# A change to a kernel

A Trainium2 kernel in raw Bass. Each change is traced through the code before it is run; then its result is given, and at the end why.

## The inputs

From the reference program:

~~~python
kernel_name = 'mk_seq_postln_d2_jaxref_r8_36e66a'
~~~

The reference program's inputs, by name, type and shape:

~~~text
L0_attn_x: float32 [4, 512, 512]
L0_attn_Wqkv: float32 [512, 384]
L0_attn_bqkv: float32 [384]
L0_attn_Wo: float32 [128, 512]
L0_attn_bo: float32 [512]
L0_ffn_gate_w: float32 [2048, 512]
L0_ffn_gate_scale: float32 [2048, 1]
L0_ffn_up_w: float32 [2048, 512]
L0_ffn_up_scale: float32 [2048, 1]
L0_ffn_down_w: float32 [512, 2048]
L0_ffn_down_scale: float32 [512, 1]
L1_attn_Wqkv: float32 [512, 384]
L1_attn_bqkv: float32 [384]
L1_attn_Wo: float32 [128, 512]
L1_attn_bo: float32 [512]
L1_ffn_w1: float32 [1376, 512]
L1_ffn_w2: float32 [1376, 512]
L1_ffn_w3: float32 [512, 1376]
~~~

## The kernel

This version passes the check below. Parts that the changes do not touch are left out, as marked.

~~~python
from contextlib import ExitStack
import numpy as np
import concourse.bass as bass
from concourse import mybir
F32 = mybir.dt.float32
F16 = mybir.dt.float16
BF16 = mybir.dt.bfloat16
F8 = mybir.dt.float8e4
I32 = mybir.dt.int32
ALU = mybir.AluOpType
ACT = mybir.ActivationFunctionType
AX = mybir.AxisListType
RMAX = bass.bass_isa.ReduceOp.max
P = 128
B, SEQ, H = 4, 512, 512
D = H // 4
KT = H // P
TT = SEQ // P
# ... lines 19 to 21 left out
NT1 = -(-F1 // P)
# ... lines 23 to 25 left out
BLK = 64
STRIPE = NT1 * P
SBLK = STRIPE // BLK
NSTR = 2 * KT * NT1 * P // STRIPE
PAIR = 2 * F1
PBLK = PAIR // BLK
# ... lines 32 to 39 left out
                0.33791524171829224, 0.44070982933044434, 0.5626170039176941,
                0.7229568362236023, 1.0], np.float32)
BOUNDS = (NF4[:-1] + NF4[1:]) * np.float32(0.5)
# ... lines 43 to 52 stand in the diff
        def sb(name, shape, dt=F32):
            return ctx.enter_context(nc.sbuf_tensor(name, shape, dt))
        def sem(name):
            return ctx.enter_context(nc.semaphore(name))
# ... lines 57 to 59 left out
        x_nat = sb("x_nat", [P, B * TT * H])
# ... lines 61 to 64 left out
        reg_n = sb("reg_n", [P, 5632 + 2048])
        sring = sb("sring", [P, 2, SEQ])
        wqkv = sb("wqkv", [P, 1536])
# ... lines 68 to 80 left out
        tmp16 = sb("tmp16", [P, 26])
# ... lines 82 to 93 left out
        rp2 = sb("rp2", [P, 24])
        rinvp2 = sb("rinvp2", [P, 24])
        fac = sb("fac", [P, 12])
# ... lines 97 to 102 left out
        xs = view(reg_t, 10240, 2048)
# ... lines 104 to 113 left out
        nraw = view(reg_n, 0, STRIPE)
        nacc = view(reg_n, 1408, STRIPE)
        nrel = [view(reg_n, 2816 + 704 * i, 704, BF16) for i in range(2)]
# ... lines 117 to 122 left out
        wq_h = view(wqkv, 0, 768, F16)
        wq_l = view(wqkv, 768, 768, F16)
        def attn_bufs(reg, at):
            return dict(qT=view(reg, at, 512), kT=view(reg, at + 512, 512), v=view(reg, at + 1024, 512),
                        oT=view(reg, at + 1536, 512),
# ... lines 128 to 133 stand in the diff
        bufs = [attn_bufs(reg_a, 0), attn_bufs(reg_t, 5632)]
        def tq3_bank(i, part):
            return ((y_ps, bank[0:4])[i // 4])[(2 * i + part) % 4]
        bank = [ctx.enter_context(nc.psum_tensor(f"bank{i}", [P, 512], F32)) for i in range(8)]
        bank16 = [t[:, :].bitcast(F16) for t in bank]
        q_ps, k_ps, v_ps, o_ps = bank[0], bank[1], bank[2], bank[3]
        roll = bank[4:8]
        g_ps, u_ps = bank[0:2], bank[2:4]
        y_ps = bank[4:8]
# ... lines 143 to 146 left out
        s_xn = [sem(f"s_xn{i}") for i in range(B)]
        s_raw = [sem("s_raw0"), sem("s_raw1")]
# ... lines 149 to 154 stand in the diff
        a_sum = sem("a_sum")
        a_neg = sem("a_neg")
# ... lines 157 to 161 left out
        v_rc = sem("v_rc")
        v_diag = sem("v_diag")
        v_sc1 = sem("v_sc1")
        v_init = sem("v_init")
        t_misc = sem("t_misc")
        v_misc = sem("v_misc")
        class AttnSems:
            def __init__(self, tag):
                self.q_mm = sem(tag + "_q_mm")
                self.k_mm = sem(tag + "_k_mm")
                self.v_mm = sem(tag + "_v_mm")
# ... lines 173 to 176 left out
                self.xt_mm = sem(tag + "_xt_mm")
# ... lines 178 to 185 left out
                self.xb = sem(tag + "_xb")
                self.y_rd = sem(tag + "_y_rd")
                self.ln = sem(tag + "_ln")
                self.xhi = sem(tag + "_xhi")
                self.xlo = sem(tag + "_xlo")
        class FfnSems:
            def __init__(self, tag):
# ... lines 193 to 195 left out
                self.xt_mm = sem(tag + "_xt_mm")
# ... lines 197 to 201 left out
                self.y_rd = sem(tag + "_y_rd")
                self.ln = sem(tag + "_ln")
                self.xb = sem(tag + "_xb")
                self.xcp = sem(tag + "_xcp")
                self.xhi = sem(tag + "_xhi")
                self.xlo = sem(tag + "_xlo")
        class QuantSems:
            def __init__(self, tag):
                self.xn = sem(tag + "_xn")
                self.rel = sem(tag + "_rel")
# ... lines 212 to 218 left out
        at = [AttnSems(f"a{l}") for l in range(2)]
        ff = [FfnSems(f"f{l}") for l in range(2)]
# ... lines 221 to 228 stand in the diff
            return sum(stream[i][0] == stream[n][0] for i in range(n + 1))
        w3_part = [(t, half, half * SBLK, SBLK if half == 0 else PBLK - SBLK) for t in range(2) for half in range(2)]
        def chunk_src(kind, m, c):
            if kind == "amax":
                return io["w12n"][4 * m + c], STRIPE
            return io["tern"][m][c], 2048
# ... lines 235 to 242 left out
        def _(sp):
            sp.dma_start(wqkv[:, :].rearrange("p (k f) -> p k f", k=KT), io["wqkv"][0]).then_inc(s_w0, 16)
            sp.dma_start(bcol[:, :, :], io["bcol"]).then_inc(s_const, 16)
            sp.dma_start(bv_bc[:, 0, :], io["bv"][0]).then_inc(s_const, 16)
            sp.dma_start(bv_bc[:, 1, :], io["bv"][1]).then_inc(s_const, 16)
            sp.dma_start(bo_bc[:, :], io["bo"][0]).then_inc(s_const, 16)
            sp.dma_start(wo[:, :], io["wo"][0]).then_inc(s_w0, 16)
            sp.dma_start(g_sc[:, :], io["gsc"]).then_inc(s_const, 16)
            sp.dma_start(u_sc[:, :], io["usc"]).then_inc(s_const, 16)
            sp.dma_start(sc_bc[:, :], io["dsc"]).then_inc(s_const, 16)
# ... lines 253 to 256 left out
            for n, (kind, m, c) in enumerate(stream):
                if n >= 2:
                    sp.wait_ge(chunk_user(n - 2), used_count(n - 2))
# ... lines 260 to 263 left out
                sp.dma_start(dst, src).then_inc(s_raw[n % 2], 16)
                if n in (8, 12, 16):
                    load_x(n // 4 - 1)
                if n == 10:
                    sp.dma_start(wraw1, io["wqkv1"]).then_inc(s_wraw1, 16)
            sp.wait_ge(at[0].y_mm, B * TT)
            sp.dma_start(wo[:, :], io["wo"][1]).then_inc(s_w1, 16)
            sp.wait_ge(at[0].xb, B * TT)
            sp.dma_start(bo_bc[:, :], io["bo"][1]).then_inc(s_w1, 16)
            def load_stripe(s):
                src = io["w12n"][s] if isinstance(s, int) else \
                    io["w12n"][bass.ds(s, 1), :, :].rearrange("a p f -> p (a f)")
                sp.dma_start(nraw, src).then_inc(s_nraw, 16)
            def copy_x(b):
                sp.wait_ge(ff[0].ln, b + 1)
                o = b * (TT * H)
                dst = x_nat[:, o:o + TT * H] if isinstance(b, int) else x_nat[:, bass.ds(o, TT * H)]
                sp.dma_start(dst, xs).then_inc(ff[0].xcp, 16)
            n_last = len(stream) - 1
            sp.wait_ge(v_raw, used_count(n_last))
            load_stripe(0)
            sp.wait_ge(nf.rel, NB)
            load_stripe(1)
            with sp.Fori(1, B) as b:
                sp.wait_ge(nf.rel, b * (2 * NB))
                load_stripe(b * 2)
                copy_x(b - 1)
                sp.wait_ge(nf.rel, b * (2 * NB) + NB)
                load_stripe(b * 2 + 1)
            def load_w3(c, dst, done):
                t, _, b0, nb = w3_part[c]
                sp.dma_start(dst[:, 0:nb * BLK], io["w3n"][t][:, b0 * BLK:(b0 + nb) * BLK]).then_inc(done, 16)
            sp.wait_ge(nf.rel, NSTR * NB)
            load_w3(2, am3[0], s_am3[0])
            sp.wait_ge(nf.dq, NSTR)
            load_w3(1, am3[1], s_am3[1])
            copy_x(B - 1)
            sp.wait_ge(v_am3, 2)
# ... lines 302 to 309 stand in the diff
                             x_nat[:, bass.ds(b * (TT * H), TT * H)].rearrange("p (t f) -> p t f", t=TT)
                             ).then_inc(s_out, 16)
            sp.wait_ge(s_out, 16 * B)
        @block.gpsimd
        def _(pool):
# ... lines 315 to 321 left out
            pool.wait_ge(v_init, 1)
            pool.partition_all_reduce(fac[:, 1:2], fac[:, 0:1], P, RMAX).then_inc(p_red, 1)
            def add_bo(l, b):
                a = at[l]
                for t in range(TT):
                    v = x_nat[:, (b * TT + t) * H:(b * TT + t + 1) * H]
                    pool.tensor_tensor(v, v, bo_bc[:, :], ALU.add).then_inc(a.xb, 1)
# ... lines 329 to 333 left out
            pool.partition_all_reduce(fac[:, 5:6], fac[:, 4:5], P, RMAX).then_inc(p_red, 1)
# ... lines 335 to 339 left out
            def norm_stripe(s):
                pool.wait_ge(s_nraw, 16 * (s + 1))
                v = nraw.rearrange("p (b c) -> p b c", c=BLK)
                r = rc[:, bass.ds(s * SBLK, SBLK)].unsqueeze(2).to_broadcast([P, SBLK, BLK])
                pool.tensor_tensor(v, v, r, ALU.mult).then_inc(nf.xn, 1)
            def add_x(b):
                f = ff[0]
                pool.wait_ge(f.y_rd, 4 * b + 4)
                for t in range(TT):
                    off = (b * TT + t) * H
                    xn = x_nat[:, bass.ds(off, H)] if not isinstance(b, int) else x_nat[:, off:off + H]
# ... lines 351 to 361 stand in the diff
                    if j == 1 and not first:
                        add_x(b - 1)
# ... lines 364 to 367 left out
            pool.wait_ge(v_init, 4)
            pool.partition_all_reduce(fac[:, 9:10], fac[:, 8:9], P, RMAX).then_inc(p_red, 1)
            def norm_w3(c):
                t, half, b0, nb = w3_part[c]
# ... lines 372 to 403 stand in the diff
        @block.scalar
        def _(act):
# ... lines 406 to 408 left out
            act.wait_ge(v_init, 2)
# ... lines 410 to 415 left out
            def compare(m, c):
# ... lines 417 to 422 left out
                act.drain()
                act.activation(below[i % 2], below[i % 2], ACT.Exp, scale=-BIG).then_inc(a_neg, 1)
            def q_evac(l, b):
# ... lines 426 to 428 left out
                act.activation(u["qT"], q_ps[:, :], ACT.Identity, bias=bqs[:, l:l + 1], scale=sc).then_inc(a.q_sb, 1)
            def x_hi(a, kt, src, b):
                act.activation(xh[:, kt, bass.ds(b * SEQ, SEQ)] if not isinstance(b, int) else
                               xh[:, kt, b * SEQ:(b + 1) * SEQ], src[:, :], ACT.Copy, scale=XSCALE).then_inc(a.xhi, 1)
            def attention(l):
                a, u = at[l], bufs[l]
                q_evac(l, 0)
                if l == 0:
                    act.wait_ge(a.v_mm, 1)
                    load_xT(1)
                    sum_abs(0)
                for b in range(B):
# ... lines 441 to 453 left out
                    if l == 1 and b == 0:
                        act.wait_ge(ff[0].xcp, 16 * B)
                    for kt in (0, 2):
                        act.wait_ge(a.t_mm, 4 * b + kt + 1)
                        act.activation(u["pT"][:, kt, :], roll[kt][:, :], ACT.Copy).then_inc(a.pt_a, 1)
                    if l == 0 and b + 2 < B:
                        act.wait_ge(a.v_mm, b + 2)
                        load_xT(b + 2)
                    act.wait_ge(a.o_mm, b + 1)
                    act.activation(u["oT"], o_ps[:, :], ACT.Copy).then_inc(a.o_sb, 1)
                    if b >= 1:
# ... lines 465 to 470 stand in the diff
                        for c in range(1, 4):
# ... lines 472 to 477 stand in the diff
            def relus_w3(c, k0, n):
                w = w3_part[c][3] * BLK
                for k in range(k0, k0 + n):
                    if k == 0:
                        act.wait_ge(n3.xn, c + 1)
# ... lines 483 to 489 stand in the diff
                relus_w3(0, k0, SHARE_A[b][i])
            def w3_hi(c):
                t, half, b0, nb = w3_part[c]
                w = nb * BLK
                act.wait_ge(n3.dq, c + 1)
                if half == 0:
                    wait(act, n3.tq_mm, 8 * t)
                act.activation(n3h[:, half * STRIPE:half * STRIPE + w], nacc[:, 0:w], ACT.Copy).then_inc(n3.hi, 1)
            def w3_tq_hi(i):
                t, r, s0, ns = tq3_groups[i]
                act.wait_ge(n3.tq_mm, 2 * i + 1)
                act.activation(w3h[:, s0:s0 + ns, (2 * t + r) * P:(2 * t + r + 1) * P],
                               tq3_bank(i, 0)[:, :].bitcast(F16)[:, 0:ns * P].rearrange(
                                   "p (s f) -> p s f", f=P), ACT.Copy).then_inc(n3.tq_a, 1)
            def ffn0():
# ... lines 505 to 512 left out
                def body(b, first):
                    for j in range(NT0):
                        n = b * NT0 + j
                        half = int(j >= SPLIT)
                        s = 2 * b + half
                        act.wait_ge(f.g_mm, n + 1)
# ... lines 519 to 526 stand in the diff
                            if not (first and half == 0 and k < 2):
                                act.wait_ge(nf.stt, m - 1)
                            act.activation(nrel[(k + half) % 2], nraw, ACT.Relu, scale=BIG,
                                           bias=-BIG * float(BOUNDS[k])).then_inc(nf.rel, 1)
# ... lines 531 to 536 stand in the diff
                            wait(act, f.tq_mm, 4 * sd if not (first and j == SPLIT) else 0)
                            act.activation(nhi, nacc, ACT.Copy).then_inc(nf.hi, 1)
                        if j == 2 and not first:
# ... lines 540 to 542 left out
                        if j == 6 and not first:
                            for kt, pb in enumerate((g_ps[1], u_ps[1], g_ps[0], u_ps[0])):
                                act.wait_ge(f.xt_mm, 4 * (b - 1) + kt + 1)
                                x_hi(f, kt, pb, b - 1)
                body(0, True)
                with act.Fori(1, B) as b:
                    body(b, False)
                act.wait_ge(nf.dq, NSTR)
# ... lines 551 to 559 stand in the diff
                    for j in range(NT1):
                        n = b * NT1 + j
                        act.wait_ge(f.g_mm, n + 1)
                        if not first or j >= 2:
                            act.wait_ge(f.lo, n - 1 if j else n)
                        act.activation(sring[:, j % 2, :], g_ps[j % 2][:, :], ACT.Silu,
# ... lines 566 to 578 stand in the diff
                    if first:
                        relus_w3(2, sum(SHARE_F[1]), NB - sum(SHARE_F[1]))
                        w3_hi(2)
                        relus_w3(3, 0, NB)
                        w3_hi(3)
# ... lines 584 to 593 left out
        def _(pe):
# ... lines 595 to 600 left out
            def project_qk(l, b):
# ... lines 602 to 604 left out
                else:
                    pe.wait_ge(ff[0].xlo, 4 * (b + 1))
# ... lines 607 to 617 left out
            def project_v(l, b):
# ... lines 619 to 629 left out
                m.then_inc(a.v_mm, 1)
            def transpose_x(src, done, banks, kts):
                for kt in kts:
                    for t in range(TT):
                        m = pe.transpose(banks[kt][:, t * P:(t + 1) * P], src[:, t * H + kt * P:t * H + (kt + 1) * P],
                                         idf[:, :])
                    m.then_inc(done, 1)
            def attention(l):
                a, u = at[l], bufs[l]
                project_qk(l, 0)
                project_v(l, 0)
                for b in range(B):
# ... lines 642 to 648 stand in the diff
                                  stop=True).then_inc(a.s_mm, 1)
                    if b + 1 < B:
# ... lines 651 to 678 left out
                                      start=(kt == 0), stop=(kt == KT - 1))
                    m.then_inc(a.o_mm, 1)
# ... lines 681 to 694 stand in the diff
                    pe.wait_ge(f.lo, n + 1)
                    pe.ldweights(hring[:, j % 4, 0:P], tile_position=(0, 0))
                    pe.wait_ge(v_tern, 12)
                    for part, ring in enumerate((hring, lring)):
                        for t in range(TT):
                            m = pe.matmul(y_ps[t][:, :], ring[:, j % 4, t * P:(t + 1) * P], td[:, j, :],
# ... lines 701 to 713 left out
                def body(b, first):
                    c0 = b * SEQ
                    for j in range(NT0):
                        n = b * NT0 + j
                        if j == 0:
                            pe.wait_ge(at[0].xlo, 4 * (b + 1))
                            pe.wait_ge(v_tern, 8)
                        for ps, w, mm, used, tqs, k in ((g_ps[j % 2], tg, f.g_mm, f.silu, nf.tq_a, 0),
# ... lines 722 to 728 left out
                            if j in (7, 8) and not first:
                                pe.wait_ge(f.xlo, 4 * (b - 1) + 2 * (j - 7) + k + 1)
                            i = 0
                            for kt in range(KT):
                                for x in (xh, xl):
                                    xv = x[:, kt, bass.ds(c0, SEQ)] if not first else x[:, kt, 0:SEQ]
                                    m = pe.matmul(ps[:, :], w[:, kt, j * P:(j + 1) * P], xv,
# ... lines 736 to 741 stand in the diff
                                    pe.wait_ge(at[0].xlo, 4 * B)
                                else:
                                    pe.wait_ge(f.y_rd, 4 * b)
# ... lines 745 to 749 left out
                        if j == 6 and not first:
                            pe.wait_ge(f.ln, b)
                            for kt, (pb, used, d) in enumerate(((g_ps[1], f.silu, 0), (u_ps[1], f.h, 0),
                                                                (g_ps[0], f.silu, 1), (u_ps[0], f.h, 1))):
                                pe.wait_ge(used, n + d)
                                transpose_x(xs, f.xt_mm, {kt: pb}, [kt])
                body(0, True)
                with pe.Fori(1, B) as b:
                    body(b, False)
# ... lines 759 to 766 stand in the diff
                    c0 = b * SEQ
                    for j in range(NT1):
                        n = b * NT1 + j
                        if j == 0:
                            pe.wait_ge(at[1].xlo, 4 * (b + 1))
                        for ps, s0, mm, used in ((g_ps[j % 2], 0, f.g_mm, f.silu),
                                                 (u_ps[j % 2], KT * NT1, f.u_mm, f.h)):
# ... lines 774 to 776 left out
                            for kt in range(KT):
                                for w, x in ((w12h, xh), (w12h, xl), (w12l, xh)):
                                    xv = x[:, kt, bass.ds(c0, SEQ)] if not first else x[:, kt, 0:SEQ]
                                    m = pe.matmul(ps[:, :], w[:, s0 + KT * j + kt, :], xv,
# ... lines 781 to 786 stand in the diff
                        if first and j == 8:
                            transpose_w3((2, 3))
                    if first:
                        for half in range(2):
                            if half:
                                pe.wait_ge(f.silu, NT1)
                                pe.wait_ge(f.h, NT1)
                                transpose_w3(range(4, 8))
                            for used in (n3.tq_a, n3.tq_d):
                                pe.wait_ge(used, 4 * (half + 1))
                            down(b, half * 2 * P, 2 * P, half)
                    else:
                        pe.wait_ge(f.y_rd, 4 * b)
                        down(b, 0, H, 1)
                def down(b, c0, w, last):
                    for j in range(NT1):
                        rows = P if j < NT1 - 1 else LASTROWS
                        pe.wait_ge(f.lo, b * NT1 + j + 1)
# ... lines 805 to 811 left out
                def transpose_w3(groups):
                    for i in groups:
                        t, r, s0, ns = tq3_groups[i]
                        if i % 4 == 0:
                            pe.wait_ge(n3.lo, 2 * t + 2)
                        for part, (src, used) in enumerate(((n3h, n3.tq_a), (n3l, n3.tq_d))):
# ... lines 818 to 822 left out
                            m.then_inc(n3.tq_mm, 1)
# ... lines 824 to 830 left out
            pe.wait_ge(nf.tq_a, 2 * NSTR)
            pe.wait_ge(nf.tq_d, 2 * NSTR)
# ... lines 833 to 836 left out
        def _(dve):
            TS, TTo, STT = dve.tensor_scalar, dve.tensor_tensor, dve.scalar_tensor_tensor
            def pow2_of(out, src):
                TS(out, src, TINY, None, ALU.max)
                dve.drain()
                o = out.bitcast(I32)
                TS(o, o, 0x7F800000, None, ALU.bitwise_and)
                dve.drain()
            def inverse_pow2(out, p2, bits):
                m = TS(out.bitcast(I32), p2.bitcast(I32), -1.0, float((254 + bits) << 23), ALU.mult, ALU.add)
                dve.drain()
                return m
            def tern(m, c):
                n = stream.index(("tern", m, c))
                chunk_wait(dve, n)
                i = 4 * m + c
                dve.wait_ge(a_neg, i + 1)
                STT(out=tern_dst(m, c), in0=raw2[n % 2], scalar=thr[:, m, 0:1], in1=below[i % 2], op0=ALU.is_ge,
                    op1=ALU.subtract, **tern_mode(m)).then_inc(v_tern, 1)
            def absmax(m, c):
                n = stream.index(("amax", m, c))
                chunk_wait(dve, n)
                k0 = (4 * m + c) * SBLK
                dve.tensor_reduce(am[:, k0:k0 + SBLK], raw2[n % 2][:, 0:STRIPE].rearrange("p (b c) -> p b c", c=BLK),
                                  AX.X, ALU.max, apply_absolute_value=True).then_inc(v_raw, 1)
# ... lines 862 to 865 left out
            def thresholds():
# ... lines 867 to 869 left out
                TS(thr[:, :, 1], thr[:, :, 0], BIG, None, ALU.mult).then_inc(v_misc, 1)
                dve.drain()
            def ln_stats(src):
                for t in range(TT):
                    dve.bn_stats(stats[:, t, :], src(t))
                dve.drain()
                for t in range(TT):
                    dve.bn_aggr(mv[:, t, :], stats[:, t, :])
                dve.drain()
            def ln_rsqrt():
                var, y, z = nv[:, 0, :], nv[:, 1, :], nv[:, 2, :]
                TS(var, mv[:, :, 1], EPS, None, ALU.add)
                dve.drain()
                TS(y.bitcast(I32), var.bitcast(I32), 1, None, ALU.logical_shift_right)
                dve.drain()
                TS(y.bitcast(I32), y.bitcast(I32), -1.0, float(0x5F3759DF), ALU.mult, ALU.add)
                dve.drain()
                for _ in range(3):
                    STT(out=z, in0=y, scalar=-0.5, in1=y, op0=ALU.mult, op1=ALU.mult)
                    dve.drain()
                    TTo(z, z, var, ALU.mult)
                    dve.drain()
                    STT(out=y, in0=z, scalar=1.5, in1=y, op0=ALU.add, op1=ALU.mult)
                    dve.drain()
# ... lines 894 to 897 left out
            def layernorm(src, dst, done):
                ln_stats(src)
                ln_rsqrt()
                ln_apply(src, dst, done)
            def x_lo(a, kt, src, b):
                c = slice(b * SEQ, (b + 1) * SEQ) if isinstance(b, int) else bass.ds(b * SEQ, SEQ)
                STT(out=xl[:, kt, c], in0=src[:, :], scalar=XSCALE, in1=xh[:, kt, c], op0=ALU.mult,
                    op1=ALU.subtract).then_inc(a.xlo, 1)
            def attention(l):
                a, u = at[l], bufs[l]
                def k_evac(b):
# ... lines 909 to 911 left out
                    else:
                        TS(u["kT"], k_ps[:, :], fac[:, 6:7], bcol[:, 1, 1:2], ALU.mult, ALU.add).then_inc(a.k_sb, 1)
                def v_evac(b):
                    dve.wait_ge(a.v_mm, b + 1)
# ... lines 916 to 919 left out
                    if l == 0:
                        TTo(out, src, bias, ALU.add).then_inc(a.v_sb, 1)
# ... lines 922 to 924 left out
                def tile(b):
                    return lambda t: x_nat[:, (b * TT + t) * H:(b * TT + t + 1) * H]
                k_evac(0)
                v_evac(0)
                for b in range(B):
                    for t in range(TT):
                        dve.wait_ge(a.s_mm, 4 * b + t + 1)
                        dve.tensor_reduce(nmax[:, t:t + 1], roll[t][:, :], AX.X, ALU.max, negate=True).then_inc(a.mx, 1)
                    if l == 0 and b == 1:
# ... lines 934 to 939 stand in the diff
                        thresholds()
                    if l == 0 and b >= 1:
                        tern(b - 1, 0)
# ... lines 943 to 948 left out
                    if l == 1 and b == 0:
                        dve.wait_ge(ff[0].xcp, 16 * B)
                        w3_diag()
                    for kt in (1, 3):
                        dve.wait_ge(a.t_mm, 4 * b + kt + 1)
                        dve.tensor_copy(u["pT"][:, kt, :], roll[kt][:, :]).then_inc(a.pt_d, 1)
# ... lines 955 to 957 left out
                        v_evac(b + 1)
                    if b >= 1:
# ... lines 960 to 965 stand in the diff
                        dve.wait_ge(s_wraw1, 16)
                        dve.tensor_reduce(fac[:, 4:5], wraw1, AX.X, ALU.max,
# ... lines 968 to 970 left out
                    dve.drain()
                    for t in range(TT):
                        dve.wait_ge(a.y_mm, 4 * b + t + 1)
# ... lines 974 to 987 stand in the diff
            def stt(ph, k, w, slot, m):
                dve.wait_ge(ph.rel, m + 1)
                if k == 0:
                    TS(nacc[:, 0:w], nrel[slot][:, 0:w], float(STEPS[0]), float(NF4[0]), ALU.min,
                       ALU.add).then_inc(ph.stt, 1)
                else:
                    STT(out=nacc[:, 0:w], in0=nrel[slot][:, 0:w], scalar=float(STEPS[k]), in1=nacc[:, 0:w],
                        op0=ALU.min, op1=ALU.add).then_inc(ph.stt, 1)
                dve.drain()
            def dequant(ph, scales, nb):
                v = nacc[:, 0:nb * BLK].rearrange("p (b c) -> p b c", c=BLK)
                TTo(v, v, scales.unsqueeze(2).to_broadcast([P, nb, BLK]), ALU.mult).then_inc(ph.dq, 1)
            def ffn0():
                f = ff[0]
                def nf_lo(s):
                    dve.wait_ge(nf.hi, s + 1)
                    TTo(nlo, nacc, nhi, ALU.subtract).then_inc(nf.lo, 1)
                    dve.drain()
# ... lines 1006 to 1012 left out
                def tile_of(t):
                    return xs[:, t * H:(t + 1) * H]
                def scale_y(b):
                    dve.wait_ge(f.d_mm, NT0 * (b + 1))
                    for t in range(TT):
                        TTo(tile_of(t), y_ps[t][:, :], sc_bc[:, :], ALU.mult).then_inc(f.y_rd, 1)
                def body(b, first):
                    for j in range(NT0):
                        n = b * NT0 + j
                        half = int(j >= SPLIT)
# ... lines 1023 to 1025 left out
                        STT(out=sring[:, j % 2, :], in0=u_ps[j % 2][:, :], scalar=u_sc[:, j:j + 1],
                            in1=sring[:, j % 2, :], op0=ALU.mult, op1=ALU.mult).then_inc(f.h, 1)
                        if j == SPLIT or (j == 0 and not first):
                            nf_lo(s - 1)
                        if not first:
                            if j == 1:
                                scale_y(b - 1)
                            if j == 3:
                                dve.wait_ge(f.xb, b)
                                ln_stats(tile_of)
                            if j == 4:
# ... lines 1037 to 1046 stand in the diff
                            dve.wait_ge(f.xt_mm, 4 * b)
                        if j in (SPLIT - 1, NT0 - 1):
                            cols = am[:, bass.ds(s * SBLK, SBLK)]
# ... lines 1050 to 1054 left out
                        if j == 6 and not first:
                            for kt, pb in enumerate((g_ps[1], u_ps[1], g_ps[0], u_ps[0])):
                                dve.wait_ge(f.xhi, 4 * (b - 1) + kt + 1)
                                x_lo(f, kt, pb, b - 1)
                body(0, True)
                with dve.Fori(1, B) as b:
# ... lines 1061 to 1072 stand in the diff
                    stt(n3, k, w, (c * NB + k) % 2, c * NB + k)
            def steps_a(b, i):
                k0 = sum(sum(p) for p in SHARE_A[:b]) + sum(SHARE_A[b][:i])
                steps_w3(0, k0, SHARE_A[b][i])
            def w3_dequant(c):
                t, _, b0, nb = w3_part[c]
                k0 = 8 * SBLK + t * PBLK + b0
                dequant(n3, am[:, k0:k0 + nb], nb)
            def w3_lo(c):
                _, half, _, nb = w3_part[c]
                w, cs = nb * BLK, half * STRIPE
                dve.wait_ge(n3.hi, c + 1)
                TTo(n3l[:, cs:cs + w], nacc[:, 0:w], n3h[:, cs:cs + w], ALU.subtract).then_inc(n3.lo, 1)
                dve.drain()
            def w3_tq_lo(i):
                t, r, s0, ns = tq3_groups[i]
                dve.wait_ge(n3.tq_mm, 2 * i + 2)
                dve.tensor_copy(w3l[:, s0:s0 + ns, (2 * t + r) * P:(2 * t + r + 1) * P],
                                tq3_bank(i, 1)[:, :].bitcast(F16)[:, 0:ns * P].rearrange(
                                    "p (s f) -> p s f", f=P)).then_inc(n3.tq_d, 1)
            def ffn1():
# ... lines 1094 to 1096 left out
                def residual(b):
                    dve.wait_ge(f.d_mm, NT1 * (b + 1))
# ... lines 1099 to 1102 left out
                    for t in range(TT):
                        tmp = ytmp[:, t * H:(t + 1) * H]
                        TTo(tmp, y_ps[t][:, :], sc_bc[:, :], ALU.mult).then_inc(f.y_rd, 1)
                    dve.drain()
# ... lines 1107 to 1109 left out
                    dve.drain()
                    layernorm(xv, xv, f.ln)
                    dve.drain()
                def body(b, first):
                    for j in range(NT1):
                        n = b * NT1 + j
                        dve.wait_ge(f.u_mm, n + 1)
# ... lines 1117 to 1133 stand in the diff
                    if first:
                        steps_w3(2, sum(SHARE_F[1]), NB - sum(SHARE_F[1]))
                        w3_dequant(2)
                        w3_lo(2)
                        steps_w3(3, 0, NB)
                        w3_dequant(3)
                        w3_lo(3)
# ... lines 1141 to 1146 left out
            def split_wqkv1():
# ... lines 1148 to 1150 left out
                dve.wait_ge(at[0].v_mm, B)
                TS(wraw1, wraw1, fac[:, 7:8], None, ALU.mult)
                dve.drain()
                dve.tensor_copy(wq_h, wraw1)
                dve.drain()
                TTo(wq_l, wraw1, wq_h, ALU.subtract)
                TS(fac[:, 6:7], fac[:, 6:7], 2.0 ** -(WBITS + XS_BITS), None, ALU.mult)
                dve.drain()
                TS(fac[:, 7:8], fac[:, 6:7], SCALE, None, ALU.mult)
            def block_scales(c0, nr, nb, r0):
                v, n = am[:, c0:c0 + nr * nb], nr * nb
                TS(rc[:, c0:c0 + n], v, 1e-38, None, ALU.max)
                v = v.rearrange("p (r b) -> p r b", b=nb)
                dve.tensor_reduce(tmp16[:, r0:r0 + nr], v, AX.X, ALU.max)
                dve.drain()
                dve.reciprocal(rc[:, c0:c0 + n], rc[:, c0:c0 + n])
# ... lines 1167 to 1172 stand in the diff
                    t, _, b0, nb = w3_part[c]
                    dve.wait_ge(s_am3[slot], 16 * (1 if c in (1, 2) else 2))
                    k0 = 8 * SBLK + t * PBLK + b0
                    dve.tensor_reduce(am[:, k0:k0 + nb], am3[slot][:, 0:nb * BLK].rearrange("p (b c) -> p b c", c=BLK),
                                      AX.X, ALU.max, apply_absolute_value=True).then_inc(v_am3, 1)
                dve.drain()
                block_scales(8 * SBLK, 2, PBLK, 2 * NT1)
                dve.wait_ge(p_red, 3)
                TS(fac[:, 10:11], fac[:, 9:10], TINY, None, ALU.max)
                dve.drain()
# ... lines 1183 to 1186 left out
                dve.drain()
# ... lines 1188 to 1201 left out
            dve.drain()
            dve.tensor_reduce(fac[:, 0:1], tmp16[:, 0:NT0], AX.X, ALU.max, apply_absolute_value=True
                              ).then_inc(v_init, 1)
            TS(bqs[:, 0:2], bcol[:, :, 0], SCALE, None, ALU.mult).then_inc(v_init, 1)
            dve.wait_ge(p_red, 1)
            pow2_of(fac[:, 2:3], fac[:, 1:2])
            inverse_pow2(fac[:, 3:4], fac[:, 2:3], -4)
            TS(g_sc[:, :], g_sc[:, :], 1.0 / XSCALE, None, ALU.mult)
            TS(u_sc[:, :], u_sc[:, :], 1.0 / XSCALE, fac[:, 3:4], ALU.mult, ALU.mult)
# ... lines 1211 to 1223 stand in the diff
            dve.drain()
            attention(1)
# ... lines 1226 to 1278 left out
~~~

## The check

Each version is built for the chip and then run in the instruction-level simulator with its race detector on. The run must end, and the outputs must be finite and agree with the reference within bounds. A version can fail by a data race, a semaphore race, a deadlock, NaN or inf, wrong values, a read of memory that it has not written, or a refusal by the build. The simulator fills memory that was never written with NaN and refuses most reads of bytes that still belong to an earlier tile.

## Change 1, to the kernel above

~~~diff
--- before.py
+++ after.py
@@ -43,10 +43,11 @@
 STEPS = NF4[1:] - NF4[:-1]
 NB = len(BOUNDS)
 BIG = 2.0 ** 60
+SHARE_0 = [0, 0, 0, 1, 2, 3, 3, 3, 3]
 SHARE = [[0, 1, 2, 1, 2, 2, 1, 3, 3, 0, 0, 0, 0, 0, 0, 0], [0, 0, 0, 0, 0, 0, 0, 0, 0, 0, 2, 2, 3, 3, 3, 2]]
 SPLIT = 9
 SHARE_A = [(0, 2), (2, 3), (2, 3), (0, 3)]
-SHARE_F = [[3, 3, 3, 3, 3, 0, 0, 0, 0, 0, 0], [0, 0, 0, 0, 0, 0, 3, 3, 2, 2, 3]]
+SHARE_F = [[3, 3, 3, 3, 3, 0, 0, 0, 0, 0, 0], [0, 0, 0, 0, 0, 2, 3, 3, 2, 2, 3]]
 def build(nc, io):
     ctx = ExitStack()
     with ctx:
@@ -128,6 +129,7 @@
                         pr=view(reg, at + 2048, 2048).rearrange("p (t k) -> p t k", t=TT),
                         pT=view(reg, at + 4096, 2048).rearrange("p (t q) -> p t q", t=TT))
         diag3 = view(reg_t, 11776, 2 * P)
+        nraw3 = [nraw, wqkv[:, 0:STRIPE]]
         am3 = [nraw, view(reg_n, 2816, STRIPE)]
         ytmp = view(reg_n, 0, TT * H)
         tq3_groups = [(t, r, s0, ns) for t in range(2) for r in range(2) for s0, ns in ((0, 8), (8, NT1 - 8))]
@@ -149,6 +151,7 @@
         s_wraw1 = sem("s_wraw1")
         s_w1 = sem("s_w1")
         s_nraw = sem("s_nraw")
+        s_raw3 = [sem("s_raw30"), sem("s_raw31")]
         s_out = sem("s_out")
         p_init = sem("p_init")
         p_red = sem("p_red")
@@ -221,8 +224,9 @@
         nf = QuantSems("nf")
         n3 = QuantSems("n3")
         stream = ([("sum", m, c) for m in range(3) for c in range(4)]
-                  + [("tern", m, c) for m in range(3) for c in range(4)]
-                  + [("amax", m, c) for m in range(2) for c in range(4)])
+                  + [("tern", 0, c) for c in range(4)] + [("amax", 0, c) for c in range(2)]
+                  + [("tern", 1, c) for c in range(4)] + [("amax", 0, 2), ("amax", 0, 3), ("amax", 1, 0)]
+                  + [("tern", 2, c) for c in range(4)] + [("amax", 1, c) for c in range(1, 4)])
         def chunk_user(n):
             return {"sum": a_sum, "tern": v_tern, "amax": v_raw}[stream[n][0]]
         def used_count(n):
@@ -302,8 +306,11 @@
             load_w3(3, am3[1], s_am3[1])
             load_w3(0, am3[0], s_am3[0])
             for c in range(1, len(w3_part)):
-                sp.wait_ge(n3.rel, c * NB)
-                load_w3(c, nraw, s_nraw)
+                if c == 1:
+                    sp.wait_ge(at[1].v_mm, B)
+                else:
+                    sp.wait_ge(n3.rel, (c - 1) * NB)
+                load_w3(c, nraw3[c % 2], s_raw3[c % 2])
             with sp.Fori(0, B) as b:
                 sp.wait_ge(ff[1].ln, b + 1)
                 sp.dma_start(io["out"][bass.ds(b, 1), :, :, :].rearrange("a p t f -> p (a t) f"),
@@ -351,11 +358,12 @@
                     tile = xs[:, t * H:(t + 1) * H]
                     m = pool.tensor_tensor(tile, tile, xn, ALU.add)
                 m.then_inc(f.xb, 1)
-            pool.wait_ge(v_rc, 1)
             def body(b, first):
                 for j in range(NT0):
                     lo0(b * NT0 + j, j)
-                    if j == 0:
+                    if j == (2 if first else 0):
+                        if first:
+                            pool.wait_ge(v_rc, 1)
                         norm_stripe(2 * b)
                     if j == SPLIT:
                         norm_stripe(2 * b + 1)
@@ -372,32 +380,32 @@
                 if c == 0:
                     pool.wait_ge(v_rc, 2)
                 else:
-                    pool.wait_ge(s_nraw, 16 * (NSTR + c))
-                v = nraw[:, 0:nb * BLK].rearrange("p (b c) -> p b c", c=BLK)
+                    pool.wait_ge(s_raw3[c % 2], 16 * ((c + 1) // 2))
+                v = nraw3[c % 2][:, 0:nb * BLK].rearrange("p (b c) -> p b c", c=BLK)
                 k0 = 8 * SBLK + t * PBLK + b0
                 r = rc[:, k0:k0 + nb].unsqueeze(2).to_broadcast([P, nb, BLK])
                 pool.tensor_tensor(v, v, r, ALU.mult).then_inc(n3.xn, 1)
             pool.wait_ge(s_w1, 32)
-            pool.wait_ge(ff[0].xcp, 16 * B)
             for b in range(B):
+                pool.wait_ge(ff[0].xcp, 16 * (b + 1))
                 pool.wait_ge(ff[0].xlo, 4 * (b + 1))
                 add_bo(1, b)
                 if b == 0:
                     norm_w3(0)
+                if b == B - 1:
+                    norm_w3(1)
             def body1(b, first):
                 f = ff[1]
-                if first:
-                    norm_w3(1)
                 for j in range(NT1):
                     n = b * NT1 + j
                     pool.wait_ge(f.hi, n + 1)
                     pool.tensor_tensor(hl1[:, j, :], sring[:, j % 2, :],
                                        hh1[:, j, :], ALU.subtract).then_inc(f.lo, 1)
                     if first:
-                        if j == 5:
+                        if j == 0:
                             norm_w3(2)
-                if first:
-                    norm_w3(3)
+                        if j == 6:
+                            norm_w3(3)
             body1(0, True)
             with pool.Fori(1, B) as b:
                 body1(b, False)
@@ -465,6 +473,8 @@
                         for kt in range(KT):
                             act.wait_ge(a.xt_mm, 4 * (b - 1) + kt + 1)
                             x_hi(a, kt, roll[kt], b - 1)
+                    elif l == 1:
+                        last_x_hi(ff[0])
                     if l == 0 and b == 0:
                         sum_abs(2)
                     if l == 0 and b >= 1:
@@ -472,6 +482,7 @@
                             compare(b - 1, c)
                     if l == 1:
                         relu_a(b, 1)
+            def last_x_hi(a):
                 for kt in range(KT):
                     act.wait_ge(a.xt_mm, 4 * (B - 1) + kt + 1)
                     x_hi(a, kt, roll[kt], B - 1)
@@ -483,7 +494,7 @@
                     m = c * NB + k
                     if m >= 2:
                         act.wait_ge(n3.stt, m - 1)
-                    act.activation(nrel[m % 2][:, 0:w], nraw[:, 0:w], ACT.Relu, scale=BIG,
+                    act.activation(nrel[m % 2][:, 0:w], nraw3[c % 2][:, 0:w], ACT.Relu, scale=BIG,
                                    bias=-BIG * float(BOUNDS[k])).then_inc(n3.rel, 1)
             def relu_a(b, i):
                 k0 = sum(sum(p) for p in SHARE_A[:b]) + sum(SHARE_A[b][:i])
@@ -519,8 +530,9 @@
                         wait(act, f.lo, n - 1 if not first or j >= 2 else 0)
                         act.activation(sring[:, j % 2, :], g_ps[j % 2][:, :], ACT.Silu,
                                        scale=g_sc[:, j:j + 1]).then_inc(f.silu, 1)
-                        k0 = sum(SHARE[half][:j])
-                        for k in range(k0, k0 + SHARE[half][j]):
+                        share = SHARE_0 if first and half == 0 else SHARE[half]
+                        k0 = sum(share[:j])
+                        for k in range(k0, k0 + share[j]):
                             if k == 0:
                                 act.wait_ge(nf.xn, s + 1)
                             m = s * NB + k
@@ -531,6 +543,8 @@
                         act.wait_ge(f.h, n + 1)
                         wait(act, f.d_mm, n - 3 if not first or j >= 4 else 0)
                         act.activation(hring[:, j % 4, :], sring[:, j % 2, :], ACT.Copy).then_inc(f.hi, 1)
+                        if first and j == 1:
+                            last_x_hi(at[0])
                         if j == SPLIT or (j == 0 and not first):
                             sd = s - 1
                             act.wait_ge(nf.dq, sd + 1)
@@ -551,9 +565,6 @@
                 act.wait_ge(f.tq_mm, 4 * (NSTR - 1))
                 act.activation(nhi, nacc, ACT.Copy).then_inc(nf.hi, 1)
                 tq_hi(NSTR - 1, NT0 - 1)
-                for kt in range(KT):
-                    act.wait_ge(f.xt_mm, 4 * (B - 1) + kt + 1)
-                    x_hi(f, kt, y_ps[kt], B - 1)
             def ffn1():
                 f = ff[1]
                 def body(b, first):
@@ -566,13 +577,13 @@
                                        scale=g1_sc[:, j:j + 1]).then_inc(f.silu, 1)
                         act.wait_ge(f.h, n + 1)
                         act.activation(hh1[:, j, :], sring[:, j % 2, :], ACT.Copy).then_inc(f.hi, 1)
+                        if first and j == 1:
+                            last_x_hi(at[1])
                         if first:
-                            if j == 0:
-                                w3_hi(0)
+                            if j in (0, 5):
+                                w3_hi(j // 5)
                             for c in (1, 2):
                                 relus_w3(c, sum(SHARE_F[c - 1][:j]), SHARE_F[c - 1][j])
-                            if j == 5:
-                                w3_hi(1)
                             if j in (8, 9):
                                 w3_tq_hi(2 * (j - 8))
                                 w3_tq_hi(2 * (j - 8) + 1)
@@ -642,7 +653,7 @@
                     pe.wait_ge(a.q_sb, b + 1)
                     pe.wait_ge(a.k_sb, b + 1)
                     if l == 1 and b == 0:
-                        pe.wait_ge(ff[0].xlo, 4 * B)
+                        pe.wait_ge(ff[0].y_rd, 4 * B)
                     for t in range(TT):
                         wait(pe, a.y_rd, 4 * (b - 1) + t + 1)
                         pe.matmul(roll[t][:, :], u["qT"][:, t * P:(t + 1) * P], u["kT"], start=True,
@@ -681,14 +692,20 @@
                     if b >= 1:
                         pe.wait_ge(a.ln, b)
                         transpose_x(x_nat[:, (b - 1) * TT * H:b * TT * H], a.xt_mm, roll, range(KT))
+                    elif l == 1:
+                        pe.wait_ge(ff[0].xcp, 16 * B)
+                        transpose_x(x_nat[:, (B - 1) * TT * H:B * TT * H], ff[0].xt_mm, roll, range(KT))
                     pe.wait_ge(a.o_sb, b + 1)
                     for t in range(TT):
+                        if l == 1 and b == 0:
+                            pe.wait_ge(ff[0].xlo, 4 * (B - 1) + t + 1)
                         wait(pe, a.xlo, 4 * (b - 1) + t + 1)
                         pe.matmul(roll[t][:, :], u["oT"][:, t * P:(t + 1) * P], wo[:, :], start=True,
                                   stop=True).then_inc(a.y_mm, 1)
+            def last_transpose_x(a, y_rd):
+                pe.wait_ge(y_rd, 4 * B)
                 pe.wait_ge(a.ln, B)
-                for kt in range(KT):
-                    transpose_x(x_nat[:, (B - 1) * TT * H:B * TT * H], a.xt_mm, roll, [kt])
+                transpose_x(x_nat[:, (B - 1) * TT * H:B * TT * H], a.xt_mm, roll, range(KT))
             def ffn0():
                 f = ff[0]
                 def down(n, j):
@@ -736,6 +753,8 @@
                                                   start=(i == 0), stop=(i == 2 * KT - 1))
                                     i += 1
                             m.then_inc(mm, 1)
+                        if first and j == 1:
+                            last_transpose_x(at[0], at[0].y_rd)
                         if j >= 2 or not first:
                             if j == 2:
                                 if first:
@@ -759,8 +778,6 @@
                 for j in (NT0 - 2, NT0 - 1):
                     down((B - 1) * NT0 + j, j)
                 tq(NSTR - 1, NT0 - 1, B * NT0 - 1, True)
-                pe.wait_ge(f.ln, B)
-                transpose_x(xs, f.xt_mm, y_ps, range(KT))
             def ffn1():
                 f = ff[1]
                 def body(b, first):
@@ -781,6 +798,8 @@
                                                   start=(i == 0), stop=(i == 3 * KT - 1))
                                     i += 1
                             m.then_inc(mm, 1)
+                        if first and j == 1:
+                            last_transpose_x(at[1], at[1].y_rd)
                         if first and j == 7:
                             pe.wait_ge(at[1].xlo, 4 * B)
                             transpose_w3((0, 1))
@@ -934,6 +953,10 @@
                         sums()
                     if b >= 1:
                         layernorm(tile(b - 1), tile(b - 1), a.ln)
+                    elif l == 1:
+                        xs_tile = lambda t: xs[:, t * H:(t + 1) * H]
+                        dve.wait_ge(ff[0].xb, B)
+                        layernorm(xs_tile, xs_tile, ff[0].ln)
                     if b + 1 < B:
                         k_evac(b + 1)
                     if l == 0 and b == 1:
@@ -960,6 +983,8 @@
                         for kt in range(KT):
                             dve.wait_ge(a.xhi, 4 * (b - 1) + kt + 1)
                             x_lo(a, kt, roll[kt], b - 1)
+                    elif l == 1:
+                        last_x_lo(ff[0])
                     if l == 0 and b >= 1:
                         tern(b - 1, 1)
                     if l == 0 and b == 2:
@@ -974,14 +999,14 @@
                         dve.wait_ge(a.xb, 4 * b + t + 1)
                         STT(out=tile(b)(t), in0=roll[t][:, :], scalar=rinv[:, t:t + 1], in1=tile(b)(t), op0=ALU.mult,
                             op1=ALU.add).then_inc(a.y_rd, 1)
-                    if l == 0 and b >= 1:
+                    if l == 0 and b in (1, 2):
                         tern(b - 1, 2)
                         tern(b - 1, 3)
+                        for m, c in (((0, 0), (0, 1)), ((0, 2), (0, 3), (1, 0)))[b - 1]:
+                            absmax(m, c)
                     dve.drain()
                 layernorm(tile(B - 1), tile(B - 1), a.ln)
-                if l == 0:
-                    for c in range(4):
-                        absmax(0, c)
+            def last_x_lo(a):
                 for kt in range(KT):
                     dve.wait_ge(a.xhi, 4 * (B - 1) + kt + 1)
                     x_lo(a, kt, roll[kt], B - 1)
@@ -1037,10 +1062,20 @@
                                 ln_rsqrt()
                             if j == 5:
                                 ln_apply(tile_of, tile_of, f.ln)
+                        elif j == 0:
+                            tern(2, 2)
+                            tern(2, 3)
                         elif j == 1:
+                            last_x_lo(at[0])
+                            for c in range(1, 4):
+                                absmax(1, c)
+                            dve.drain()
+                            w12_scales()
+                        elif j == 10:
                             split_wqkv1()
-                        k0 = sum(SHARE[half][:j])
-                        for k in range(k0, k0 + SHARE[half][j]):
+                        share = SHARE_0 if first and half == 0 else SHARE[half]
+                        k0 = sum(share[:j])
+                        for k in range(k0, k0 + share[j]):
                             stt(nf, k, STRIPE, (k + half) % 2, s * NB + k)
                         if j == 9 and not first:
                             dve.wait_ge(f.xcp, b * 16)
@@ -1061,12 +1096,7 @@
                     body(b, False)
                 nf_lo(NSTR - 1)
                 scale_y(B - 1)
-                dve.wait_ge(f.xb, B)
-                layernorm(tile_of, tile_of, f.ln)
                 tq_lo(NSTR - 1, NT0 - 1)
-                for kt in range(KT):
-                    dve.wait_ge(f.xhi, 4 * (B - 1) + kt + 1)
-                    x_lo(f, kt, y_ps[kt], B - 1)
             def steps_w3(c, k0, n):
                 w = w3_part[c][3] * BLK
                 for k in range(k0, k0 + n):
@@ -1117,17 +1147,17 @@
                         dve.wait_ge(f.silu, n + 1)
                         STT(out=sring[:, j % 2, :], in0=u_ps[j % 2][:, :], scalar=u1_sc[:, j:j + 1],
                             in1=sring[:, j % 2, :], op0=ALU.mult, op1=ALU.mult).then_inc(f.h, 1)
+                        if first and j == 1:
+                            last_x_lo(at[1])
                         if j == 1 and not first:
                             residual(b - 1)
                         if first:
-                            if j == 0:
-                                w3_lo(0)
+                            if j in (0, 5):
+                                w3_lo(j // 5)
                             for c in (1, 2):
                                 steps_w3(c, sum(SHARE_F[c - 1][:j]), SHARE_F[c - 1][j])
                             if j == 4:
                                 w3_dequant(1)
-                            if j == 5:
-                                w3_lo(1)
                             if j in (8, 9):
                                 w3_tq_lo(2 * (j - 8))
                                 w3_tq_lo(2 * (j - 8) + 1)
@@ -1167,6 +1197,12 @@
                 pow2_of(rp2[:, r0:r0 + nr], tmp16[:, r0:r0 + nr])
                 inverse_pow2(rinvp2[:, r0:r0 + nr], rp2[:, r0:r0 + nr], WBITS)
                 TTo(v, v, rinvp2[:, r0:r0 + nr].unsqueeze(2).to_broadcast([P, nr, nb]), ALU.mult).then_inc(v_rc, 1)
+                dve.drain()
+            def w12_scales():
+                block_scales(0, 2 * NT1, 8, 0)
+                TTo(tmp16[:, 0:NT1], rp2[:, 0:NT1], rp2[:, NT1:2 * NT1], ALU.mult)
+                dve.drain()
+                dve.tensor_reduce(fac[:, 8:9], tmp16[:, 0:NT1], AX.X, ALU.max).then_inc(v_init, 1)
                 dve.drain()
             def w3_scales():
                 for slot, c in ((1, 1), (0, 2), (1, 3), (0, 0)):
@@ -1211,13 +1247,6 @@
             TS(sc_bc[:, :], sc_bc[:, :], fac[:, 2:3], 2.0 ** 4, ALU.mult, ALU.mult).then_inc(v_init, 1)
             dve.drain()
             attention(0)
-            for c in range(4):
-                absmax(1, c)
-            dve.drain()
-            block_scales(0, 2 * NT1, 8, 0)
-            TTo(tmp16[:, 0:NT1], rp2[:, 0:NT1], rp2[:, NT1:2 * NT1], ALU.mult)
-            dve.drain()
-            dve.tensor_reduce(fac[:, 8:9], tmp16[:, 0:NT1], AX.X, ALU.max).then_inc(v_init, 1)
             ffn0()
             dve.memset(n3h[:, PAIR:NATW], 0.0)
             dve.memset(n3l[:, PAIR:NATW], 0.0)
~~~

### Trace

1. Hunks in order.
   - Constants: `SHARE_0` is new, and `SHARE_F[1]` goes from sum 13 to 15.
   - Buffers and semaphores: `nraw3` (slot 1 is `wqkv[:, 0:STRIPE]`) and `s_raw3`.
   - `stream` is reordered.
   - SP: w3 loads go through `nraw3`.
   - Pool: `v_rc` wait moved to j==2; `xcp` wait split by b; `norm_w3(1..3)` moved.
   - ACT/PE/DVE: the last x transposes (`last_transpose_x`, `last_x_hi`, `last_x_lo`) move into `ffn0` j==1, `ffn1` j==1 and `attention(1)` b==0, on banks 4-7.
   - DVE: `tern(2,2..3)`, `absmax(1,1..3)`, `w12_scales` and `split_wqkv1` move into `ffn0`; the last ffn0 layernorm moves into `attention(1)`.

2. Does consumption follow the new stream? Indices are tern0 12-15, amax 16-17, tern1 18-21, amax 22-24, tern2 25-28, amax 29-31. DVE at b=1 does tern(0,0..3), then absmax (0,0),(0,1). At b=2 it does tern(1,0..3), then (0,2),(0,3),(1,0). At b=3 it does tern(2,0),(2,1). In ffn0 j=0 it does tern(2,2),(2,3), and at j=1 absmax(1,1..3). The order is identical. `used_count` counts per kind, so chunk 31 waits for `v_raw` 6, which is chunk 29 (`amax(1,1)`).

3. Can ACT's compares stall? `compare(2,3)` runs in ACT's b=3. Chunk 28 loads after chunk 26, tern(2,1), which DVE issues in b=3 itself. `compare(1,0)` needs chunk 18, loaded after absmax(0,0) at the end of DVE b=1, which needs nothing from ACT's b=2. The `compare` preamble is left out; nothing printed makes a cycle.

4. Do later ffn0 uses see finished data? PE's gate matmuls wait for `v_tern` 8, already reached in attention. `td` is read after `pe.wait_ge(v_tern, 12)` in `down`, which begins at j=2. DVE reaches 12 at j=0. Stripe loading keeps `sp.wait_ge(v_raw, used_count(n_last))`, 8, so `nraw` cannot land on a live raw chunk. `nrel` and `nacc` are written only after `nf.xn` 1, which follows that load.

5. Pool's j==2 placement: `lo0(2,2)` needs `f.hi` 3, ACT needs `f.h` 3, and DVE gives that after `w12_scales`. Then `v_rc` 1 is already present. ACT's first relu is at j=3 since `SHARE_0[0:3]` is zero. `SHARE_0` sums to 15, equal to `NB`, and has nine entries for j 0..8. DVE uses the same `share`, so relu and stt counts agree. `norm_stripe(1)` at j=9 needs the load gated on `nf.rel` 15, reached at j=8.

6. `w12_scales` scratch: `dve.drain()` precedes it, so `am` is complete. `block_scales` drains before the reciprocal, and `pow2_of` and `inverse_pow2` drain after it, so `v_rc` covers `rc`. A drain follows before `rp2` is read. `v_init` becomes 4 here, as Pool expects. `split_wqkv1` at j==10 still precedes layer 1; the placement of `wraw1` is left out.

7. ffn0 j==1 tail. PE waits for `y_rd` 16 and `ln` 4, then transposes into banks 4-7, raising `at[0].xt_mm` to 13..16. ACT's hi(1) needs only `f.h` 2, which DVE issues before `last_x_lo`. ACT then gives `xhi` 13..16 and DVE `xlo` 13..16. PE's first `down` at j=2 waits for `at[0].xlo` 16, so y_ps is not overwritten early. The PSUM page warns that two engines on one bank and quadrant collide; here PE, ACT and DVE take each bank in turn through `xt_mm`, `xhi` and `xlo`. Body b=0 reads only columns 0..511 of `xh`, so it does not need the late tile.

8. attention(1), b=0: are the score banks free? y_ps was last read by `scale_y(B-1)`, and PE now waits for `ff[0].y_rd` 16. DVE reduces scores, then waits for `xb` 4. Pool's `add_x(B-1)` stands in left-out lines, but the old code waited for the same count. Layernorm gives `ff[0].ln` 4, then SP `copy_x(3)` gives `xcp` 64.

9. xs against bufs[1]: pT sits at 9728..11776 of `reg_t`, overlapping xs at 10240..12288. ACT and DVE both wait for `ff[0].xcp` 64 before writing pT, and `w3_diag` follows the same wait. DVE's layernorm comes earlier in its own order. The overlap is closed. pr ends at 9728.

10. The transposes after o_mm: PE waits for `xcp` 64 and reads x_nat tile 3; `ff[0].xt_mm` moves from 12 to 16. ACT `last_x_hi(ff[0])` precedes `relu_a(0,1)`, so it does not hang behind `n3.xn`. PE's y matmuls wait for `xlo` 12+t+1 per bank. `add_bo(1,3)` modifies tile 3 only after `xlo` 16, hence after the transposes read it.

11. Pool cycle? `add_bo(1,0)` needs `xcp` 16 and `xlo` 4, both from ffn0. Then `norm_w3(0)` blocks on `v_rc` 2, given by `w3_scales`, whose call is left out. Its later loads follow `copy_x(3)`, so `ln` 4 must come first. The printed lines between ffn0 and attention(1) hold no such call, and the new layernorm precedes the left-out lines after `tern(b-1, 0)`. No printed line creates the cycle.
    Partial `xcp` counts: DVE waits `f.xcp >= b*16` at j==9 before the next `ln`, so only one copy is in flight. The DMA page's warning about shared counts is met.

12. wqkv reuse: part 1 loads after `at[1].v_mm` 4. The TensorE page says matmuls complete in program order, so all projections have finished reading. Split-time writes are long done. Width 1408 fits in 1536. `s_raw3[1]` goes 16 for c=1 and 32 for c=3; `s_raw3[0]` goes 16 for c=2. Pool's formula gives 16, 16, 32. Part 2 waits for `n3.rel` 15 (the `SHARE_A` total), part 3 for 30. Each frees exactly its slot, and part 3 issues after part 1 was consumed.

13. ffn1 pacing: `norm_w3(2)` at j=0 needs rel 15, done in attention. `norm_w3(3)` at j=6 needs rel 30, reached at ACT j=4. Relu c=2 begins at j=5, where `w3_hi(1)` now comes first. DVE's `w3_lo(1)` also precedes the k=0 write of `nacc`. `w3_dequant(1)` at j=4 precedes both. The trailing `NB - sum` is zero on both engines. `last_transpose_x(at[1])` precedes `transpose_w3` at j=7, which waits for `xlo` 16.

14. Names: the `last_*` helpers are defined at engine scope before any engine calls attention, and the new `elif j == 0` pairs with `if not first`. Operands are of kinds already used.

15. Nothing traced fails. The riskiest access is the reuse of `wqkv` as a stripe buffer, closed by `sp.wait_ge(at[1].v_mm, B)`; next is xs living into attention(1), closed by the `ff[0].xcp` waits. The remaining doubt is in left-out lines. The forecast is a pass.

Verdict before the run: it passes the check (chance of passing: 82 in 100).

### Result

The version passed the check.

## Why change 1 passed

A near version failed with a data race:

~~~text
RaceCondition: Single-core race (core 0)
WRITE(reg_n) without proper synchronization with prior op READ(reg_n) which is Activation instruction #470, but this WRITE is only synchronized with Activation instructions through #468.
Prior Instruction I-1500 : ACT Activation wait:S[n3_dq]>=2 out=[dt.float16@reg_n_set+9856:[[15360, 128], [1, 1344]]] in=[dt.float32@reg_n_set+1408:[[7680, 128], [1, 1344]], 0, 1, 0] func=ActivationFunctionType.Copy  update:S[n3_hi]++1
[cut]
~~~

From that version to this one:

~~~diff
--- before.py
+++ after.py
@@ -581,10 +581,8 @@
                             last_x_hi(at[1])
                         if first:
-                            if j == 0:
-                                w3_hi(0)
+                            if j in (0, 5):
+                                w3_hi(j // 5)
                             for c in (1, 2):
                                 relus_w3(c, sum(SHARE_F[c - 1][:j]), SHARE_F[c - 1][j])
-                            if j == 5:
-                                w3_hi(1)
                             if j in (8, 9):
                                 w3_tq_hi(2 * (j - 8))
@@ -1155,12 +1153,10 @@
                             residual(b - 1)
                         if first:
-                            if j == 0:
-                                w3_lo(0)
+                            if j in (0, 5):
+                                w3_lo(j // 5)
                             for c in (1, 2):
                                 steps_w3(c, sum(SHARE_F[c - 1][:j]), SHARE_F[c - 1][j])
                             if j == 4:
                                 w3_dequant(1)
-                            if j == 5:
-                                w3_lo(1)
                             if j in (8, 9):
                                 w3_tq_lo(2 * (j - 8))
~~~

The easiest break is `nacc` at j==5 of the first `ffn1` body. The change raises `SHARE_F[1]` at j=5 from 0 to 2, so part 2's first two steps now run there. DVE's k==0 step overwrites `nacc`, which still holds part 1 for ACT's `w3_hi(1)` to copy into `n3h`.

In this version ACT issues `w3_hi(j // 5)` before `relus_w3`, and DVE issues `w3_lo(j // 5)` before `steps_w3`. `w3_lo(1)` waits for `n3.hi` 2, so ACT's copy is complete before DVE goes on to write `nacc`.

In the near version both calls stood after the steps. DVE's k==0 write waited only for `n3.rel` 31, which the first part 2 relu gives, and ACT issued `w3_hi(1)` after the two relus. The message fits: the prior read is ACT #470, waiting `S[n3_dq]>=2`, 1344 elements at `reg_n` offset 1408 (`nacc`), and the write was ordered only through #468, likely that first relu. The cut message does not print the writer; likely it is DVE's k==0 `TS` in `stt`.

The rule is that a write needs a semaphore path from the earlier read of the same bytes on another engine. The kernel was not run on a chip.

The trace in hindsight. The forecast was right. Step 13 decided it: `w3_hi(1)` and `w3_lo(1)` come before part 2's k=0 write of `nacc`. One clause of step 1 is wrong: `split_wqkv1` does not move into `ffn0`; it already stood there at j == 1 and moves to j == 10, and nothing later rests on that clause. Step 15 ranked the `wqkv` reuse and xs as riskiest, while the near version's run points to step 13's order.

Several steps leaned on left-out code, among them step 3 on the `compare` preamble, step 5 on the body of `lo0`, step 6 on the placement of `wraw1`, step 8 on part of `add_x`'s surroundings, and step 11 on where `w3_scales` is called. The result settles these doubts for the simulator: no deadlock or race appeared.

To carry over. When a schedule table moves the first step of a new part to an earlier trip, check that every reader of the shared accumulator's previous part, on each engine, is issued and waited for before that first overwrite.
